# Two attention blocks around six windowed layers, then mixture of experts

A Trainium2 kernel in raw Bass, and a series of changes to it. Each change is traced through the code, then its result is given.

The kernel normalises four sequences of 512 tokens and runs them through an attention block, a seed normalisation, six layers of windowed attention with a gated feed-forward, a second attention block and a routed set of 16 experts. Each engine has its own instruction stream, and the compute engines loop over the batch; the residual streams stay in `xT` and `zT`, and matmul results pass through the eight banks of `bank`. Every layer normalisation is a chain through `ln_tensor`, `ln_vector` and `ln_scalar`, with one semaphore per link and k + 1 as its count in step k. `step_done` strings the steps together: a `tick` memset raises it to 1, every later step raises it by one at its end, and step k awaits k + 1. Within a step, further semaphores order each buffer and bank between the engines.

## The inputs

The reference program's inputs, by name, type and shape:

~~~text
L0_attn_x: float32 [4, 512, 128]
L0_attn_Wd_q_w: float32 [128, 64]
L0_attn_Wd_q_b: float32 [64]
L0_attn_Wu_q_w: float32 [64, 128]
L0_attn_Wu_q_b: float32 [128]
L0_attn_Wq_r_w: float32 [64, 128]
L0_attn_Wq_r_b: float32 [128]
L0_attn_Wk_r_w: float32 [128, 128]
L0_attn_Wk_r_b: float32 [128]
L0_attn_Wd_kv_w: float32 [128, 64]
L0_attn_Wd_kv_b: float32 [64]
L0_attn_Wu_k_w: float32 [64, 128]
L0_attn_Wu_k_b: float32 [128]
L0_attn_Wu_v_w: float32 [64, 128]
L0_attn_Wu_v_b: float32 [128]
L0_attn_Wo_w: float32 [128, 128]
L0_attn_Wo_b: float32 [128]
L0_ffn_Wqkv: float32 [6, 128, 3072]
L0_ffn_q_scale: float32 [6, 64]
L0_ffn_k_scale: float32 [6, 64]
L0_ffn_Wo: float32 [6, 1024, 128]
L0_ffn_ln_g: float32 [6, 128]
L0_ffn_ln_b: float32 [6, 128]
L0_ffn_W1: float32 [6, 128, 682]
L0_ffn_b1: float32 [6, 682]
L0_ffn_W2: float32 [6, 341, 128]
L0_ffn_b2: float32 [6, 128]
L1_attn_wq: float32 [128, 128]
L1_attn_bq: float32 [128]
L1_attn_wk: float32 [128, 128]
L1_attn_bk: float32 [128]
L1_attn_wv: float32 [128, 128]
L1_attn_bv: float32 [128]
L1_attn_wo: float32 [128, 128]
L1_attn_bo: float32 [128]
L1_ffn_gate_w: float32 [16, 128]
L1_ffn_w1: float32 [16, 128, 512]
L1_ffn_w2: float32 [16, 512, 128]
~~~

## The kernel

This version passes the check below. Parts that the changes do not touch are left out, as marked.

~~~python
from contextlib import ExitStack
import concourse.bass as bass
from concourse import mybir
import numpy as np
F32 = mybir.dt.float32
BF16 = mybir.dt.bfloat16
U32 = mybir.dt.uint32
I32 = mybir.dt.int32
ALU = mybir.AluOpType
ACT = mybir.ActivationFunctionType
AX = mybir.AxisListType
P = 128
BATCH, SEQ = 4, 512
TILES = SEQ // P
TOKENS = BATCH * SEQ
NT = TOKENS // P
EPS = 1e-5
AH, AD = 16, 8
UNITS = TILES * AH
PBUF = 4
DEPTH, LH, LD, WIN = 6, 16, 64, 32
PAIRS = LH // 2
INNER = LH * LD
FF = int(P * 4 * 2 / 3)
FCH = [(0, 128), (128, 128), (256, FF - 256)]
NEG = -1e30
NE, DFF = 16, 512
CAP = 160
HC = CAP // 2
SLOTS = NE * CAP
class Chain:
    def __init__(self, eng, sem, start):
        self.eng, self.sem, self.value = eng, sem, start
    def link(self, ins):
        ins.then_inc(self.sem, 1)
        self.value = self.value + 1
        self.eng.wait_ge(self.sem, self.value)
def build(nc, I, out):
    with ExitStack() as ctx:
        def sb(name, shape, dt=F32):
            return ctx.enter_context(nc.sbuf_tensor(name, shape, dt))
        def sem(name):
            return ctx.enter_context(nc.semaphore(name))
        bank = ctx.enter_context(nc.psum_tensor("bank", [P, 8, 512], F32))
# ... lines 45 to 83 left out
        xn = sb("xn", [P, SEQ])
        tick = sb("tick", [P, 1])
        eps = sb("eps", [P, 1])
        xs = sb("xs", [P, WIN + SEQ])
# ... lines 88 to 122 left out
        disp = nc.dram_tensor("dispatch_rows", (SLOTS + TOKENS, P), F32, kind="Internal").ap()
        yrow = nc.dram_tensor("expert_rows", (SLOTS, P), F32, kind="Internal").ap()
# ... lines 125 to 127 left out
        ln_mean, ln_c, ln_sq, ln_var, ln_r, ln_i, ln_out = (
            sem(n) for n in ("ln_mean", "ln_c", "ln_sq", "ln_var", "ln_r", "ln_i", "ln_out"))
        step_done = sem("step_done")
        a_lat, a_latc, a_q, a_k, a_v, a_vc = (sem(n) for n in ("a_lat", "a_latc", "a_q", "a_k", "a_v", "a_vc"))
        a_qf, a_kf, a_ch, a_rc = sem("a_qf"), sem("a_kf"), sem("a_ch"), sem("a_rc")
# ... lines 133 to 152 left out
        def settle(eng):
            eng.sem_inc(settled, 1)
        def ln_tensor(pe, k, src, b0, b1):
            pe.matmul(bank[:, b0, :], mean_w[:, :], src, start=True, stop=True).then_inc(ln_mean, 1)
            pe.wait_ge(ln_sq, k + 1)
            pe.matmul(bank[:, b1, :], mean_w[:, :], sqn[:, :], start=True, stop=True).then_inc(ln_var, 1)
        def ln_vector(dve, k, src, dst, b0, b1):
            dve.wait_ge(ln_mean, k + 1)
            dve.tensor_tensor(xc[:, :], src, bank[:, b0, :], ALU.subtract).then_inc(ln_c, 1)
            dve.wait_ge(ln_r, k + 1)
            dve.reciprocal(sqn[:, :], rstd[:, :]).then_inc(ln_i, 1)
            dve.wait_ge(ln_i, k + 1)
            dve.tensor_tensor(dst, xc[:, :], sqn[:, :], ALU.mult).then_inc(ln_out, 1)
        def ln_scalar(act, k, b1):
            act.wait_ge(ln_c, k + 1)
            act.activation(sqn[:, :], xc[:, :], ACT.Square).then_inc(ln_sq, 1)
            act.wait_ge(ln_var, k + 1)
            act.activation(rstd[:, :], bank[:, b1, :], ACT.Sqrt, bias=eps[:, 0:1]).then_inc(ln_r, 1)
# ... lines 171 to 176 left out
        def col(name):
            return I[name].rearrange("(p o) -> p o", o=1)
# ... lines 179 to 198 left out
        LOADED = 16 * (len(const_loads) + len(weight_loads))
        SEED, LAYER0, ATT1, MOE0 = BATCH, 2 * BATCH, (2 + DEPTH) * BATCH, (3 + DEPTH) * BATCH
        NIT = DEPTH * BATCH
        @block.sync
        def _(sp):
            sp.dma_start(ident[:, :], I["c_ident"]).then_inc(ld_x, 16)
            sp.dma_start(big[:, 0, :].rearrange("p (a d) -> p a d", d=P), xrows).then_inc(ld_x, 16)
            for dst, src in const_loads + weight_loads:
                sp.dma_start(dst, src).then_inc(ld_c, 16)
            sp.wait_ge(zeros_set, 1)
            for j in range(5):
                sp.dma_start(disp[j * 512:(j + 1) * 512, :].rearrange("(p r) d -> p (r d)", r=4),
                             oTl[:, 0, :]).then_inc(m_zero, 16)
            def load_layer(l, first):
                sp.wait_ge(l_v, l * (4 * TILES * BATCH))
                settle(sp)
                sp.wait_ge(l_qk, l * (TILES * BATCH))
                settle(sp)
                sp.dma_start(wqkv[:, :], I["L0_ffn_Wqkv"][l, :, :]).then_inc(ld_qkv, 16)
                sp.wait_ge(l_wo, l * BATCH)
                sp.dma_start(wol[:, :, :], I["L0_ffn_Wo"][l, :, :].rearrange("(a p) d -> p a d", p=P)).then_inc(ld_o, 16)
                if not first:
                    sp.wait_ge(step_done, l * BATCH + LAYER0 + 1)
                sp.dma_start(w1[:, :], I["L0_ffn_W1"][l, :, :]).then_inc(ld_f, 16)
                sp.dma_start(w2[:, 0:2, :], I["L0_ffn_W2"][l, 0:256, :].rearrange("(a p) d -> p a d", p=P)).then_inc(ld_f, 16)
                sp.dma_start(w2[0:FCH[2][1], 2, :], I["L0_ffn_W2"][l, 256:FF, :]).then_inc(ld_f, 16)
                for j, name in enumerate(("L0_ffn_ln_g", "L0_ffn_ln_b", "L0_ffn_b2")):
                    sp.dma_start(lb[:, j:j + 1], I[name][l, :].rearrange("(p o) -> p o", o=1)).then_inc(ld_f, 16)
                for j in range(6):
                    c0, n = FCH[j % 3]
                    c0 += FF * (j // 3)
                    sp.dma_start(lb[0:n, 3 + j:4 + j], I["L0_ffn_b1"][l, c0:c0 + n].rearrange("(p o) -> p o", o=1)).then_inc(ld_f, 16)
                for j, name in enumerate(("L0_ffn_q_scale", "L0_ffn_k_scale")):
                    sp.dma_start(qks[:, j, :], I[name][l, :].rearrange("(o d) -> o d", o=1).broadcast_to([P, LD])).then_inc(ld_f, 16)
            load_layer(0, True)
            with sp.Fori(1, DEPTH) as l:
                load_layer(l, False)
            for e in range(NE):
                if e >= 2:
                    sp.wait_ge(m_h, e - 1)
                    sp.wait_ge(m_y, e - 1)
                sp.dma_start(ew1[:, e % 2, :], I["L1_ffn_w1"][e]).then_inc(m_w[e % 2], 16)
                sp.dma_start(ew2[:, e % 2, :, :], I["L1_ffn_w2"][e].rearrange("(f p) d -> p f d", p=P)).then_inc(m_w[e % 2], 16)
            sp.wait_ge(m_fin, 4)
            sp.dma_start(out.rearrange("a (c p) d -> p (a c) d", p=P), fin).then_inc(m_out, 16)
            sp.wait_ge(m_out, 16)
        LDF = 14 * 16
        @block.gpsimd
        def _(pool):
# ... lines 248 to 253 left out
            with pool.Fori(0, DEPTH) as l:
                pool.wait_ge(l_tab, l * 3 + 3)
                settle(pool)
                with pool.Fori(0, BATCH) as b:
                    for i in range(TILES):
                        T = (l * BATCH + b) * TILES + i
# ... lines 260 to 281 left out
            for j in range(2):
                pool.wait_ge(m_yo[j], 16 * NE // 2)
            for i in range(NT):
                pool.indirect_dma_start(gat[:, i, :], None, yrow,
                                        bass.IndirectOffsetOnAxis(ap=idx[:, 1, i:i + 1], axis=0)).then_inc(m_g, 16)
        @block.tensor
        def _(pe):
            pe.wait_ge(ld_x, 32)
            xin = big[:, 0, :].rearrange("p (a d) -> p a d", d=P)
            for b in range(BATCH):
                for c in range(TILES):
                    t = pe.transpose(bank[:, b, c * P:(c + 1) * P], xin[:, b * TILES + c, :], ident[:, :])
                t.then_inc(x_tr, 1)
            pe.wait_ge(ld_c, LOADED)
            pe.wait_ge(x_in, BATCH)
            def attention(a):
                base = ATT1 if a else 0
                with pe.Fori(0, BATCH) as b:
                    k, n = base + b, a * BATCH + b
                    pe.wait_ge(step_done, k + 1)
                    ln_tensor(pe, k, xT[:, b, :], 0, 1)
                    pe.wait_ge(ln_out, k + 1)
                    if a == 0:
                        pe.matmul(bank[0:64, 2, :], wdq[:, :], xn[:, :], start=True, stop=True).then_inc(a_lat, 1)
                        pe.matmul(bank[0:64, 3, :], wdkv[:, :], xn[:, :], start=True, stop=True).then_inc(a_lat, 1)
                        pe.wait_ge(a_latc, 2 * n + 1)
                        pe.matmul(bank[:, 4, :], wuq[:, :], cq, start=True, stop=True)
                        pe.matmul(bank[:, 5, :], wqr[:, 0, :], cq, start=True, stop=True)
                        pe.matmul(bank[:, 6, :], wqr[:, 1, :], cq, start=True, stop=True).then_inc(a_q, 1)
                        pe.wait_ge(a_latc, 2 * n + 2)
                        pe.matmul(bank[:, 7, :], wuk[:, :], ckv, start=True, stop=True)
                        pe.matmul(bank[:, 2, :], wkr[:, 0, :], xn[:, :], start=True, stop=True)
                        pe.matmul(bank[:, 3, :], wkr[:, 1, :], xn[:, :], start=True, stop=True).then_inc(a_k, 1)
                        for c in range(TILES):
                            m = pe.matmul(bank[:, 0, c * P:(c + 1) * P], ckv[:, c * P:(c + 1) * P], wuv[:, :],
                                          start=True, stop=True)
                        m.then_inc(a_v, 1)
                    else:
                        pe.matmul(bank[:, 5, :], wq1[:, 0, :], xn[:, :], start=True, stop=True)
# ... lines 321 to 330 left out
                    def scores(u):
                        qt, h = divmod(u, AH)
                        g, j = divmod(h, 4)
                        if u >= 4:
                            pe.wait_ge(a_p, n * UNITS + u - 3)
                        pe.matmul(bank[:, u % 4, :], qm[32 * g:32 * g + 32, j, qt * P:(qt + 1) * P],
                                  kf[32 * g:32 * g + 32, :], start=True, stop=True,
                                  tile_position=(32 * g, 0)).then_inc(a_s, 1)
                    def turn(u):
                        pe.wait_ge(a_p, n * UNITS + u + 1)
                        if u >= 2:
                            pe.wait_ge(a_tc, n * UNITS + u - 1)
                        for c in range(TILES):
                            t = pe.transpose(bank[:, 4 + u % 2, c * P:(c + 1) * P],
                                             pr[:, u % PBUF, c * P:(c + 1) * P], ident[:, :])
                        t.then_inc(a_t, 1)
                    def weigh(u):
                        qt, h = divmod(u, AH)
                        pe.wait_ge(a_tc, n * UNITS + u + 1)
                        for c in range(TILES):
                            m = pe.matmul(bank[:, 6, h * AD:(h + 1) * AD], pT[:, u % 2, c * P:(c + 1) * P],
                                          va[:, c, h * AD:(h + 1) * AD], start=(c == 0), stop=(c == TILES - 1))
                        m.then_inc(a_pv, 1)
                        if h == AH - 1:
                            pe.wait_ge(a_on, n * TILES + qt + 1)
                            pe.transpose(bank[:, 7, qt * P:(qt + 1) * P], on[:, qt % 2, :], ident[:, :]).then_inc(a_ot, 1)
                    scores(0)
                    scores(1)
                    for u in range(UNITS):
                        if u + 2 < UNITS:
                            scores(u + 2)
                        turn(u)
                        if u >= 1:
                            weigh(u - 1)
                    weigh(UNITS - 1)
                    pe.wait_ge(a_otc, n + 1)
                    pe.matmul(bank[:, 0, :], wo[:, a, :], oT, start=True, stop=True).then_inc(a_wo, 1)
            attention(0)
            with pe.Fori(0, BATCH) as b:
                k = SEED + b
                pe.wait_ge(step_done, k + 1)
                ln_tensor(pe, k, xT[:, b, :], 0, 1)
            with pe.Fori(0, DEPTH) as l:
                pe.wait_ge(ld_qkv, l * 16 + 16)
                pe.wait_ge(ld_o, l * 16 + 16)
                pe.wait_ge(ld_f, l * LDF + LDF)
                settle(pe)
                with pe.Fori(0, BATCH) as b:
                    it = l * BATCH + b
                    k = LAYER0 + it
                    pe.wait_ge(step_done, k + 1)
                    pe.wait_ge(l_xs, 2 * it + 2)
                    def project(i):
                        T = it * TILES + i
                        if i >= 1:
                            pe.wait_ge(l_trc, 2 * T)
                        for c in range(4):
                            m = pe.matmul(bank[:, c, :], xs[:, WIN + i * P:WIN + (i + 1) * P],
                                          wqkv[:, c * 512:(c + 1) * 512], start=True, stop=True)
                        m.then_inc(l_qk, 1)
                        wv = wqkv[:, 2 * INNER:].rearrange("p (a r d) -> p r a d", r=2, d=LD)
                        for w in range(4):
                            if w >= 2:
                                pe.wait_ge(l_vc, 4 * T + w - 1)
                            s = i * P + w * WIN
                            for r in range(2):
                                m = pe.matmul(bank[64 * r:64 * r + 64, 4 + w % 2, :], xs[:, s:s + 2 * WIN],
                                              wv[:, r, :, :], start=True, stop=True)
                            m.then_inc(l_v, 1)
                    def turn_qk(i):
                        T = it * TILES + i
                        pe.wait_ge(l_yq, T + 1)
                        for c in range(PAIRS):
                            pe.transpose(bank[:, c // 4, (c % 4) * P:(c % 4 + 1) * P], rotB[:, c * P:(c + 1) * P], ident[:, :])
                        pe.wait_ge(l_yk, T + 1)
                        for c in range(PAIRS):
                            t = pe.transpose(bank[:, 2 + c // 4, (c % 4) * P:(c % 4 + 1) * P],
                                             rotB[:, INNER + c * P:INNER + (c + 1) * P], ident[:, :])
                        t.then_inc(l_tr, 1)
                    def scores(i):
                        T = it * TILES + i
# ... lines 412 to 428 left out
                    def turn_p(i):
                        T = it * TILES + i
                        pe.wait_ge(l_pn, T + 1)
                        if i + 1 < TILES:
                            pe.wait_ge(l_vc, 4 * T + 8)
                        else:
                            pe.wait_ge(l_vc, 4 * T + 4)
                        for c in range(PAIRS):
                            t = pe.transpose(bank[:, 4 + c // 4, (c % 4) * P:(c % 4 + 1) * P], sc[:, 2, c * P:(c + 1) * P], ident[:, :])
                        t.then_inc(l_pt, 1)
                    def weigh(i):
                        T = it * TILES + i
# ... lines 441 to 461 left out
                        m = pe.matmul(bank[:, 0, :], wol[:, c, :], oTl[:, c, :], start=(c == 0), stop=(c == PAIRS - 1))
                    m.then_inc(l_wo, 1)
                    pe.wait_ge(l_xf, 2 * it + 2)
                    ln_tensor(pe, k, xf[:, :], 1, 2)
                    pe.wait_ge(l_fn, it + 1)
                    for j in range(3):
                        c0, n = FCH[j]
                        pe.matmul(bank[0:n, 3 + j, :], w1[:, FF + c0:FF + c0 + n], xn[:, :], start=True, stop=True).then_inc(f_h, 1)
                        dst = (6, 7, 0)[j]
                        pe.matmul(bank[0:n, dst, :], w1[:, c0:c0 + n], xn[:, :], start=True, stop=True).then_inc(f_h, 1)
                    for j in range(3):
                        pe.wait_ge(f_hd, 3 * it + j + 1)
                        n = FCH[j][1]
                        m = pe.matmul(bank[:, 1, :], w2[0:n, j, :], hT[0:n, j, :], start=(j == 0), stop=(j == 2))
                    m.then_inc(f_y, 1)
            pe.wait_ge(x_sum, BATCH)
            attention(1)
            with pe.Fori(0, BATCH) as b:
                k = MOE0 + b
                pe.wait_ge(step_done, k + 1)
                ln_tensor(pe, k, xT[:, b, :], 0, 1)
            pe.wait_ge(step_done, MOE0 + BATCH + 1)
            zf = zT[:, :, :].rearrange("p b t -> p (b t)")
            for i in range(NT):
                m = pe.matmul(bank[:, 2, i * NE:(i + 1) * NE], zf[:, i * P:(i + 1) * P], gw[:, :], start=True, stop=True)
            m.then_inc(m_lg, 1)
            for i in range(NT):
                t = pe.transpose(bank[:, 3 + i // 4, (i % 4) * P:(i % 4 + 1) * P], zf[:, i * P:(i + 1) * P], ident[:, :])
            t.then_inc(m_tk, 1)
            pe.wait_ge(m_oh, 1)
            pe.matmul(bank[:, 7, 0:256], upper[:, :], rt[:, 3, :], start=True, stop=True)
            pe.matmul(bank[:, 0, 0:256], ones[:, :], rt[:, 3, :], start=True, stop=True).then_inc(m_cum, 1)
            pe.wait_ge(m_idx, 2)
            pe.wait_ge(m_tkc, 4)
            pe.wait_ge(m_xd, 16)
            def bring(e):
                if e >= 2:
                    pe.wait_ge(m_dc, e - 1)
                for c in range(2):
                    t = pe.transpose(bank[:, e % 2, c * HC:(c + 1) * HC], xd[:, 2 * e + c, :], ident[0:HC, 0:HC])
                t.then_inc(m_d, 1)
# ... lines 503 to 515 left out
                if e >= 2:
                    pe.wait_ge(m_yc, e - 1)
                for c in range(2):
                    for f in range(4):
                        m = pe.matmul(bank[0:HC, 4 + e % 2, c * P:(c + 1) * P], eh[:, e % 2, f // 2, f % 2, c * HC:(c + 1) * HC],
                                      ew2[:, e % 2, f, :], start=(f == 0), stop=(f == 3))
                m.then_inc(m_y, 1)
            pe.wait_ge(m_yc, NE)
            xflat = xT[:, :, :].rearrange("p b t -> p (b t)")
            for q in range(4):
                for i in range(4 * q, 4 * q + 4):
                    t = pe.transpose(bank[:, (6, 7, 0, 1)[q], (i % 4) * P:(i % 4 + 1) * P], xflat[:, i * P:(i + 1) * P], ident[:, :])
                t.then_inc(m_xo, 1)
        @block.scalar
        def _(act):
            def attention(a):
                base = ATT1 if a else 0
                with act.Fori(0, BATCH) as b:
                    k, n = base + b, a * BATCH + b
                    act.wait_ge(step_done, k + 1)
                    ln_scalar(act, k, 1)
                    if a == 0:
                        act.wait_ge(a_lat, 2 * n + 1)
                        act.activation(cq, bank[0:64, 2, :], ACT.Identity, bias=bias[0:64, 0:1]).then_inc(a_latc, 1)
                        act.wait_ge(a_lat, 2 * n + 2)
                        act.activation(ckv, bank[0:64, 3, :], ACT.Identity, bias=bias[0:64, 1:2]).then_inc(a_latc, 1)
                    act.wait_ge(a_v, n + 1)
                    act.activation(va[:, :, :], bank[:, 0, :].rearrange("p (c d) -> p c d", c=TILES), ACT.Copy).then_inc(a_vc, 1)
                    def copy_t(u):
                        act.wait_ge(a_t, n * UNITS + u + 1)
                        if u >= 2:
                            act.wait_ge(a_pv, n * UNITS + u - 1)
                        act.activation(pT[:, u % 2, :], bank[:, 4 + u % 2, :], ACT.Copy).then_inc(a_tc, 1)
                    for u in range(UNITS):
                        act.wait_ge(a_mx, n * UNITS + u + 1)
                        if u >= PBUF:
                            act.wait_ge(a_t, n * UNITS + u - PBUF + 1)
                        act.activation(pr[:, u % PBUF, :], bank[:, u % 4, :], ACT.Exp, bias=nmx[:, u:u + 1],
                                       accum_out=rsum[:, u:u + 1]).then_inc(a_p, 1)
                        if u >= 1:
                            copy_t(u - 1)
                    copy_t(UNITS - 1)
                    act.wait_ge(a_ot, (n + 1) * TILES)
                    act.activation(oT, bank[:, 7, :], ACT.Identity,
                                   bias=bias[:, 8 + 6 * a:9 + 6 * a]).then_inc(a_otc, 1)
            for b in range(BATCH):
                act.wait_ge(x_tr, b + 1)
                act.activation(xT[:, b, :], bank[:, b, :], ACT.Copy).then_inc(x_in, 1)
            act.wait_ge(ld_c, LOADED)
            act.wait_ge(init, 5)
            attention(0)
            act.wait_ge(m_zero, 5 * 16)
            with act.Fori(0, BATCH) as b:
                act.wait_ge(step_done, SEED + b + 1)
                ln_scalar(act, SEED + b, 1)
            with act.Fori(0, DEPTH) as l:
                act.wait_ge(ld_f, l * LDF + LDF)
                with act.Fori(0, BATCH) as b:
                    it = l * BATCH + b
                    k = LAYER0 + it
                    act.wait_ge(step_done, k + 1)
                    act.activation(xs[0:64, WIN:], zT[0:64, b, :], ACT.Copy).then_inc(l_xs, 1)
                    def squares(i):
                        T = it * TILES + i
                        act.wait_ge(l_qk, T + 1)
                        act.activation(sq, bank[:, 0:4, :].rearrange("p a t -> p (a t)"), ACT.Square).then_inc(l_sq, 1)
                        if i >= 2:
                            act.wait_ge(l_pv, T - 1)
                        for w in range(4):
                            act.wait_ge(l_v, 4 * T + w + 1)
                            act.activation(v2[:, i % 2, w, :], bank[:, 4 + w % 2, :], ACT.Copy).then_inc(l_vc, 1)
                    squares(0)
                    for i in range(TILES):
                        T = it * TILES + i
                        act.wait_ge(l_tr, T + 1)
                        act.activation(qT[:, i % 2, :, :], bank[:, 0:2, :].rearrange("p a (c t) -> p (a c) t", t=P), ACT.Copy).then_inc(l_trc, 1)
                        act.activation(kT[:, :, WIN + i * P:WIN + (i + 1) * P],
                                       bank[:, 2:4, :].rearrange("p a (c t) -> p (a c) t", t=P), ACT.Copy).then_inc(l_trc, 1)
                        act.wait_ge(l_e, T + 1)
                        act.activation(sc[:, 1, :], sc[:, 0, :], ACT.Exp, scale=8.0).then_inc(l_p, 1)
                        if i + 1 < TILES:
                            squares(i + 1)
                        act.wait_ge(l_pt, T + 1)
                        if i >= 1:
                            act.wait_ge(l_pv, T)
                        act.activation(sc[:, 3, :], bank[:, 4:6, :].rearrange("p a t -> p (a t)"), ACT.Copy).then_inc(l_ptc, 1)
                        act.wait_ge(l_pv, T + 1)
                        act.activation(oTl[:, :, i * P:(i + 1) * P],
                                       bank[:, 6:8, :].rearrange("p a (c t) -> p (a c) t", t=P), ACT.Copy).then_inc(l_oc, 1)
                    act.wait_ge(l_res, it + 1)
                    settle(act)
                    act.activation(xf[0:64, :], zT[0:64, b, :], ACT.Copy).then_inc(l_xf, 1)
                    ln_scalar(act, k, 2)
                    for j in range(3):
                        n = FCH[j][1]
                        act.wait_ge(f_h, 6 * it + 2 * j + 1)
                        act.activation(gates[0:n, j, :], bank[0:n, 3 + j, :], ACT.Gelu, bias=lb[0:n, 6 + j:7 + j]).then_inc(f_g, 1)
            attention(1)
            with act.Fori(0, BATCH) as b:
                act.wait_ge(step_done, MOE0 + b + 1)
                ln_scalar(act, MOE0 + b, 1)
            act.wait_ge(m_tk, 1)
            for q in range(4):
                act.activation(xtok[:, 4 * q:4 * q + 4, :], bank[:, 3 + q, :].rearrange("p (a d) -> p a d", d=P), ACT.Copy).then_inc(m_tkc, 1)
            act.wait_ge(m_sh, 1)
            act.activation(rt[:, 1, :], rt[:, 0, :], ACT.Exp).then_inc(m_ex, 1)
            for e in range(NE):
                act.wait_ge(m_h, e + 1)
                if e >= 2:
                    act.wait_ge(m_y, e - 1)
                for r in range(2):
                    act.activation(eh[:, e % 2, r, :, :], bank[:, 2 + r, 0:2 * CAP].rearrange("p (c t) -> p c t", c=2),
                                   ACT.Gelu_apprx_tanh).then_inc(m_hc, 1)
        def out_rows(dve, e):
            dve.wait_ge(m_y, e + 1)
            if e >= 2:
                dve.wait_ge(m_yo[e % 2], 16 * (e // 2))
            dve.tensor_copy(yo[:, e % 2, :, :], bank[0:HC, 4 + e % 2, 0:2 * P].rearrange("p (c d) -> p c d", c=2)).then_inc(m_yc, 1)
        @block.vector
        def _(dve):
            NEWTON = 2 + 3 * 3
            def inverse_root(ch, out, s):
                u = small[:, 5, :]
                ch.link(dve.tensor_scalar(s, s, 1e-24, None, ALU.max))
                ch.link(dve.tensor_scalar(out.bitcast(I32), s.bitcast(I32), -0.5, float(0x5F3759DF), ALU.mult, ALU.add))
                for _ in range(3):
                    ch.link(dve.scalar_tensor_tensor(out=u, in0=s, scalar=-0.5, in1=out, op0=ALU.mult, op1=ALU.mult))
                    ch.link(dve.tensor_tensor(u, u, out, ALU.mult))
                    ch.link(dve.scalar_tensor_tensor(out=out, in0=u, scalar=1.5, in1=out, op0=ALU.add, op1=ALU.mult))
            def attention(a):
                base = ATT1 if a else 0
                with dve.Fori(0, BATCH) as b:
                    k, n = base + b, a * BATCH + b
                    dve.wait_ge(step_done, k + 1)
                    ln_vector(dve, k, xT[:, b, :], xn[:, :], 0, 1)
                    ch = Chain(dve, a_ch, n * 7)
                    for which in range(2):
                        dve.wait_ge((a_q, a_k)[which], n + 1)
                        plain, swap, up = ((5, 6, 4), (2, 3, 7))[which]
                        c = (4 + 6 * a) + 2 * which
                        ch.link(dve.scalar_tensor_tensor(out=tA, in0=bank[:, plain, :], scalar=bias[:, c:c + 1],
                                                         in1=ropeC[:, a, :], op0=ALU.add, op1=ALU.mult))
                        ch.link(dve.scalar_tensor_tensor(out=tB, in0=bank[:, swap, :], scalar=bias[:, c + 1:c + 2],
                                                         in1=ropeS[:, a, :], op0=ALU.add, op1=ALU.mult))
                        dst = (qf, kf)[which]
                        if a == 0:
                            ch.link(dve.tensor_tensor(tA, tA, tB, ALU.add))
                            fin_op = dve.scalar_tensor_tensor(out=dst, in0=bank[:, up, :], scalar=bias[:, 2 + which:3 + which],
                                                              in1=tA, op0=ALU.add, op1=ALU.add)
                        else:
                            ch.link(dve.tensor_tensor(rstd[:, :], tA, tB, ALU.add))
                            fin_op = dve.tensor_copy(dst, rstd[:, :])
                        if which == 0:
                            ch.link(fin_op)
                            for j in range(4):
                                dve.tensor_scalar(qm[:, j, :], qf, headsel[:, a, j:j + 1], None, ALU.mult).then_inc(a_qf, 1)
                        else:
                            fin_op.then_inc(a_kf, 1)
                    for u in range(UNITS):
                        dve.wait_ge(a_s, n * UNITS + u + 1)
                        dve.tensor_reduce(nmx[:, u:u + 1], bank[:, u % 4, :], AX.X, ALU.max, negate=True).then_inc(a_mx, 1)
                        qt, h = divmod(u, AH)
                        if h == 2 and qt >= 1:
                            normalise(n, qt - 1)
                    normalise(n, TILES - 1)
                    dve.wait_ge(a_wo, n + 1)
                    dve.scalar_tensor_tensor(out=xT[:, b, :], in0=bank[:, 0, :], scalar=bias[:, 9 + 6 * a:10 + 6 * a],
                                             in1=xT[:, b, :], op0=ALU.add, op1=ALU.add).then_inc(step_done, 1)
            def normalise(n, qt):
                hs = slice(qt * AH, (qt + 1) * AH)
                dve.wait_ge(a_pv, n * UNITS + (qt + 1) * AH)
                dve.wait_ge(a_p, n * UNITS + (qt + 1) * AH)
                dve.reciprocal(rinv[:, hs], rsum[:, hs]).then_inc(a_rc, 1)
                dve.wait_ge(a_rc, n * TILES + qt + 1)
                if qt >= 2:
                    dve.wait_ge(a_ot, n * TILES + qt - 1)
                dve.tensor_tensor(on[:, qt % 2, :].rearrange("p (h d) -> p h d", d=AD),
                                  bank[:, 6, 0:P].rearrange("p (h d) -> p h d", d=AD),
                                  rinv[:, hs].unsqueeze(2).broadcast_to([P, AH, AD]), ALU.mult).then_inc(a_on, 1)
            dve.wait_ge(ld_c, LOADED)
            dve.wait_ge(x_in, BATCH)
            dve.tensor_copy(maskw[:, :], maskw_f[:, :]).then_inc(masks_set, 1)
            dve.tensor_copy(maskr[:, :], maskr_f[:, :]).then_inc(masks_set, 1)
            dve.wait_ge(init, 5)
            dve.wait_ge(masks_set, 2)
            dve.memset(tick[:, :], 0.0).then_inc(step_done, 1)
            attention(0)
            with dve.Fori(0, BATCH) as b:
                k = SEED + b
                dve.wait_ge(step_done, k + 1)
                ln_vector(dve, k, xT[:, b, :], zT[:, b, :], 0, 1)
                dve.wait_ge(ln_out, k + 1)
                dve.memset(tick[:, :], 0.0).then_inc(step_done, 1)
            with dve.Fori(0, DEPTH) as l:
                dve.wait_ge(ld_f, l * LDF + LDF)
                h = LD // 2
                qk2 = qks[:, :, :]
                dve.tensor_tensor(rotCl[:, :, :].rearrange("p c (a d) -> p c a d", a=2), rotC[:, :, :].rearrange("p c (a d) -> p c a d", a=2),
                                  qk2.unsqueeze(1).broadcast_to([P, TILES, 2, LD]), ALU.mult).then_inc(l_tab, 1)
                for lo in range(2):
                    o, s = (slice(0, h), slice(h, LD)) if lo == 0 else (slice(h, LD), slice(0, h))
                    dve.tensor_tensor(rotSl[:, :, :].rearrange("p c (a d) -> p c a d", a=2)[:, :, :, o],
                                      rotS[:, :, :].rearrange("p c (a d) -> p c a d", a=2)[:, :, :, o],
                                      qk2[:, :, s].unsqueeze(1).broadcast_to([P, TILES, 2, h]), ALU.mult).then_inc(l_tab, 1)
                dve.wait_ge(l_tab, l * 3 + 3)
                settle(dve)
                with dve.Fori(0, BATCH) as b:
                    it = l * BATCH + b
                    k = LAYER0 + it
                    dve.wait_ge(step_done, k + 1)
                    dve.tensor_copy(xs[64:P, WIN + 1:], zT[64:P, b, 0:SEQ - 1]).then_inc(l_xs, 1)
                    ch = Chain(dve, l_ch, it * ((4 + NEWTON) * TILES))
                    ss, nrm = small[:, 0, :], small[:, 1, :]
                    mx, den, rden = small[:, 2, 0:LH], small[:, 3, 0:LH], small[:, 4, 0:LH]
                    def rotate(i):
                        T = it * TILES + i
                        dve.wait_ge(l_sq, T + 1)
                        ch.link(dve.tensor_reduce(ss, sq.rearrange("p (h d) -> p h d", d=LD), AX.X, ALU.add))
                        inverse_root(ch, nrm, ss)
                        dve.tensor_tensor(qn.rearrange("p (h d) -> p h d", d=LD),
                                          bank[:, 0:4, :].rearrange("p a (h d) -> p (a h) d", d=LD),
                                          nrm.unsqueeze(2).broadcast_to([P, 2 * LH, LD]), ALU.mult).then_inc(l_qn, 1)
                        dve.wait_ge(l_qn, T + 1)
                        dve.tensor_tensor(rotA.rearrange("p (a h d) -> p a h d", a=2, h=LH), qn.rearrange("p (a h d) -> p a h d", a=2, h=LH),
                                          rotCl[:, i, :].rearrange("p (a d) -> p a d", a=2).unsqueeze(2).broadcast_to([P, 2, LH, LD]),
                                          ALU.mult).then_inc(l_ra, 1)
                        dve.wait_ge(l_ra, T + 1)
                        dve.wait_ge(l_rb, 2 * T + 2)
                        dve.tensor_tensor(rotB[:, 0:INNER], rotA[:, 0:INNER], rotB[:, 0:INNER], ALU.add).then_inc(l_yq, 1)
                    def softmax(i):
                        T = it * TILES + i
# ... lines 747 to 763 left out
                    dve.wait_ge(l_wo, it + 1)
                    dve.tensor_tensor(zT[:, b, :], bank[:, 0, :], zT[:, b, :], ALU.add).then_inc(l_res, 1)
                    dve.wait_ge(l_res, it + 1)
                    settle(dve)
                    dve.tensor_copy(xf[64:P, 1:], zT[64:P, b, 0:SEQ - 1]).then_inc(l_xf, 1)
                    dve.wait_ge(l_xf, 2 * it + 2)
                    ln_vector(dve, k, xf[:, :], sqn[:, :], 1, 2)
                    dve.wait_ge(ln_out, k + 1)
                    dve.tensor_scalar(xn[:, :], sqn[:, :], lb[:, 0:1], lb[:, 1:2], ALU.mult, ALU.add).then_inc(l_fn, 1)
                    for j in range(3):
                        n = FCH[j][1]
                        dve.wait_ge(f_h, 6 * it + 2 * j + 2)
                        dve.wait_ge(f_g, 3 * it + j + 1)
                        dve.scalar_tensor_tensor(out=hT[0:n, j, :], in0=bank[0:n, (6, 7, 0)[j], :], scalar=lb[0:n, 3 + j:4 + j],
                                                 in1=gates[0:n, j, :], op0=ALU.add, op1=ALU.mult).then_inc(f_hd, 1)
                    dve.wait_ge(f_y, it + 1)
                    dve.scalar_tensor_tensor(out=zT[:, b, :], in0=bank[:, 1, :], scalar=lb[:, 2:3],
                                             in1=zT[:, b, :], op0=ALU.add, op1=ALU.add).then_inc(step_done, 1)
            with dve.Fori(0, BATCH) as b:
                dve.wait_ge(step_done, ATT1 + 1)
                dve.tensor_tensor(xT[:, b, :], xT[:, b, :], zT[:, b, :], ALU.add).then_inc(x_sum, 1)
            dve.wait_ge(x_sum, BATCH)
            attention(1)
            with dve.Fori(0, BATCH) as b:
                k = MOE0 + b
                dve.wait_ge(step_done, k + 1)
                ln_vector(dve, k, xT[:, b, :], zT[:, b, :], 0, 1)
                dve.wait_ge(ln_out, k + 1)
                dve.memset(tick[:, :], 0.0).then_inc(step_done, 1)
            def g3(j):
                return rt[:, j, :].rearrange("p (i e) -> p i e", e=NE)
            def bc(v):
                return v.unsqueeze(2).broadcast_to([P, NT, NE])
            def per_e(j):
                return moe_c[:, j, :].unsqueeze(1).broadcast_to([P, NT, NE])
            mxl, mxv, sume, prob, s1, r1, keep, wgt = (rs[:, j, 0:NT] for j in range(8))
            ch = Chain(dve, m_ch, 0)
            dve.wait_ge(m_lg, 1)
            lg = bank[:, 2, 0:256].rearrange("p (i e) -> p i e", e=NE)
            ch.link(dve.tensor_reduce(mxl, lg, AX.X, ALU.max))
            dve.tensor_tensor(g3(0), lg, bc(mxl), ALU.subtract).then_inc(m_sh, 1)
            dve.wait_ge(m_sh, 1)
            ch.link(dve.scalar_tensor_tensor(out=g3(2), in0=g3(0), scalar=0.0, in1=per_e(0), op0=ALU.is_equal, op1=ALU.mult))
            ch.link(dve.tensor_reduce(mxv, g3(2), AX.X, ALU.max))
            dve.tensor_tensor(g3(3), g3(2), bc(mxv), ALU.is_equal).then_inc(m_oh, 1)
# ... lines 809 to 846 left out
def constants():
# ... lines 848 to 884 left out
    c["c_maskr"] = np.tile(np.concatenate([m, pad], 0), (1, PAIRS)).astype(f)
# ... lines 886 to 892 left out
def kernel(**inputs):
# ... lines 894 to 911 left out
    for name, v in a.items():
        arrays[f"in_{name}"] = v
        aps[name] = nc.dram_tensor(f"in_{name}", v.shape, mybir.dt.from_np(v.dtype), kind="ExternalInput").ap()
    out = nc.dram_tensor("out_0", (BATCH, SEQ, P), F32, kind="ExternalOutput").ap()
# ... lines 916 to 919 left out
~~~

## The check

Each version is built for the chip and then run in the instruction-level simulator with its race detector on. The run must end, and the outputs must be finite and agree with the reference within bounds. A version can fail by a data race (a PSUM bank conflict among them), a semaphore race, a deadlock, NaN or inf, wrong values, a read of memory that it has not written, or a refusal by the build. The simulator fills memory that was never written with NaN and refuses most reads of bytes that still belong to an earlier tile.

## Change 1, to the kernel above

~~~diff
--- before.py
+++ after.py
@@ -532,7 +532,7 @@
                 base = ATT1 if a else 0
                 with act.Fori(0, BATCH) as b:
                     k, n = base + b, a * BATCH + b
-                    act.wait_ge(step_done, k + 1)
+                    act.wait_ge(step_done, k)
                     ln_scalar(act, k, 1)
                     if a == 0:
                         act.wait_ge(a_lat, 2 * n + 1)
~~~

The change lowers by one the count of `step_done` that the scalar engine awaits at the head of each pass of `attention`. Two things are to be checked: whether the wait on `ln_c` in `ln_scalar` orders the write of `sqn` behind the previous step's last read of it, and whether the later writes of `cq`, `va` and `pT` stay behind the previous pass's reads.

With the first `tick` memset counted, `step_done` at k means that step k - 2 has ended. On the scalar engine no instruction stands between the lowered wait and `act.wait_ge(ln_c, k + 1)`. That count comes from the subtract in `ln_vector`, behind `dve.wait_ge(step_done, k + 1)` and `ln_mean`. The last read of `sqn` in step k - 1 is the multiply that raises `ln_out` or, ahead of k = 32, the `tensor_scalar` that raises `l_fn`. The tensor engine awaits either one before the matmuls that lead to that step's `step_done`, so the Square follows it.

`cq`, `va` and `pT` are written later on the scalar engine's in-order queue, so they too stand behind `ln_c` at k + 1. The previous pass reads them in matmuls that precede its `a_wo` matmul, and the Trainium skill, "TensorE: Matmul & The Clock Gate", states that matmuls complete in program order. `a_wo` gates the `xT` update that raises `step_done` to k + 1. All three writes therefore follow those reads.

Verdict: it passes the check.

Result: the version passed the check.

## Change 2, to the kernel above

~~~diff
--- before.py
+++ after.py
@@ -702,7 +702,7 @@
             attention(0)
             with dve.Fori(0, BATCH) as b:
                 k = SEED + b
-                dve.wait_ge(step_done, k + 1)
+                dve.wait_ge(step_done, k)
                 ln_vector(dve, k, xT[:, b, :], zT[:, b, :], 0, 1)
                 dve.wait_ge(ln_out, k + 1)
                 dve.memset(tick[:, :], 0.0).then_inc(step_done, 1)
@@ -722,7 +722,7 @@
                 with dve.Fori(0, BATCH) as b:
                     it = l * BATCH + b
                     k = LAYER0 + it
-                    dve.wait_ge(step_done, k + 1)
+                    dve.wait_ge(step_done, k)
                     dve.tensor_copy(xs[64:P, WIN + 1:], zT[64:P, b, 0:SEQ - 1]).then_inc(l_xs, 1)
                     ch = Chain(dve, l_ch, it * ((4 + NEWTON) * TILES))
                     ss, nrm = small[:, 0, :], small[:, 1, :]
~~~

The change lowers by one the count of `step_done` that the vector engine awaits in the seed loop and in the layer loop. Two things are to be checked: whether the wait on `ln_mean` in `ln_vector` orders the seed loop's reads of `xT` behind their writes, and whether the copy into `xs[64:P, WIN + 1:]` finds `zT[64:P, b, 0:SEQ - 1]` complete and `xs` no longer being read.

In the seed loop the first instruction behind the lowered wait is the subtract of `ln_vector`, which also follows `dve.wait_ge(ln_mean, k + 1)`. That count comes from the matmul the tensor engine issues after its unchanged `pe.wait_ge(step_done, k + 1)`. For k = 4 to 7 it awaits 5 to 8. The memset and the four passes of `attention(0)` make 5, so every write of `xT` has ended.

In the layer loop the copy awaits k = 8 + it, and step j ends at count j + 2. For l = 0, `zT[:, b, :]` comes from step 4 + b, which ends at 6 + b, under the awaited 8 + b. For later l it was last written by step k - 4, which ends at k - 2; step k - 1 writes another b.

`xs` is read in `project`. The last V matmul of a step brings `l_v` to 16 * it + 16, which the scalar engine awaits in `squares(3)` before its copy into `xf`. The vector engine passed `dve.wait_ge(l_xf, 2 * it + 2)` in that step, and matmuls complete in program order. The old reads are over.

Verdict: it passes the check.

Result: the version passed the check.

## Change 3, to the kernel above

~~~diff
--- before.py
+++ after.py
@@ -780,13 +780,13 @@
                     dve.scalar_tensor_tensor(out=zT[:, b, :], in0=bank[:, 1, :], scalar=lb[:, 2:3],
                                              in1=zT[:, b, :], op0=ALU.add, op1=ALU.add).then_inc(step_done, 1)
             with dve.Fori(0, BATCH) as b:
-                dve.wait_ge(step_done, ATT1 + 1)
+                dve.wait_ge(step_done, ATT1)
                 dve.tensor_tensor(xT[:, b, :], xT[:, b, :], zT[:, b, :], ALU.add).then_inc(x_sum, 1)
             dve.wait_ge(x_sum, BATCH)
             attention(1)
             with dve.Fori(0, BATCH) as b:
                 k = MOE0 + b
-                dve.wait_ge(step_done, k + 1)
+                dve.wait_ge(step_done, k)
                 ln_vector(dve, k, xT[:, b, :], zT[:, b, :], 0, 1)
                 dve.wait_ge(ln_out, k + 1)
                 dve.memset(tick[:, :], 0.0).then_inc(step_done, 1)
~~~

The change lowers by one the count of `step_done` that the vector engine awaits before adding `zT` to `xT` and in the `MOE0` loop. Two things are to be checked: whether the sum's read of `zT[:, b, :]` is ordered behind the last layer step's write for every `b`, and whether the `MOE0` loop's `ln_vector` reads `xT` only after `attention(1)` has written it.

`step_done` holds 1 after the `tick` memset and j + 2 once step j has ended. The last layer runs steps 28 to 31, whose final `scalar_tensor_tensor` writes `zT[:, 0, :]` to `zT[:, 3, :]` and raises the count to 30, 31, 32 and 33. `ATT1` is (2 + 6) * 4 = 32, so `dve.wait_ge(step_done, ATT1)` passes with step 31 still open. For b = 0, 1 and 2 the sum is ordered. For b = 3 it reads `zT[:, 3, :]`, and no wait between that write and the read covers it: `f_y` stands before the write.

Both are vector instructions, but the Trainium skill's page "VectorE: DVE Perf Modes" says that the drain after each vector instruction does not make such a read safe. The page also measured that one intervening vector instruction removes the stale read; three sums intervene here, so it is the check's rule that is broken.

In the `MOE0` loop `ln_vector` awaits `ln_mean` at k + 1, whose matmul follows `pe.wait_ge(step_done, k + 1)`, 37 for b = 0. `attention(1)` ends at 37, so `xT` is complete there.

Verdict: it fails with a data race.

Result: the version failed with a data race.

~~~text
RaceCondition: Single-core race (core 0)
READ(zT) without proper synchronization with prior op WRITE(zT) which is DVE instruction #2573, but this READ is only synchronized with DVE instructions through #2572.
Prior Instruction I-5955 : DVE TensorScalarPtr wait:S[f_y]>=R[DVE_tmp_5905] out=[dt.float32@zT_set:R[DVE_tmp_5911][[2048, 128], [1, 512]]] in=[dt.float32@bank_set+512:[[4096, 128], [1, 512]], dt.float32@lb_set+2:[[10, 128], [1, 1]], dt.float32@zT_set:R[DVE_tmp_5911][[2048, 128], [1, 512]]] op0=AluOpType.add reverse0=False op1=AluOpType.add reverse1=False apply_transpose=False is_tensor_scalar_addr=False is_scalar_tensor_tensor=True is_tensor_tensor_scan=False negate_second_output=False  update:S[step_done]++1
[cut]
~~~

## Change 4, on top of change 2

~~~diff
--- before.py
+++ after.py
@@ -612,7 +612,7 @@
                         act.activation(gates[0:n, j, :], bank[0:n, 3 + j, :], ACT.Gelu, bias=lb[0:n, 6 + j:7 + j]).then_inc(f_g, 1)
             attention(1)
             with act.Fori(0, BATCH) as b:
-                act.wait_ge(step_done, MOE0 + b + 1)
+                act.wait_ge(step_done, MOE0 + b)
                 ln_scalar(act, MOE0 + b, 1)
             act.wait_ge(m_tk, 1)
             for q in range(4):
@@ -646,7 +646,7 @@
                 base = ATT1 if a else 0
                 with dve.Fori(0, BATCH) as b:
                     k, n = base + b, a * BATCH + b
-                    dve.wait_ge(step_done, k + 1)
+                    dve.wait_ge(step_done, k)
                     ln_vector(dve, k, xT[:, b, :], xn[:, :], 0, 1)
                     ch = Chain(dve, a_ch, n * 7)
                     for which in range(2):
@@ -702,7 +702,7 @@
             attention(0)
             with dve.Fori(0, BATCH) as b:
                 k = SEED + b
-                dve.wait_ge(step_done, k)
+                dve.wait_ge(step_done, k + 1)
                 ln_vector(dve, k, xT[:, b, :], zT[:, b, :], 0, 1)
                 dve.wait_ge(ln_out, k + 1)
                 dve.memset(tick[:, :], 0.0).then_inc(step_done, 1)
@@ -722,7 +722,7 @@
                 with dve.Fori(0, BATCH) as b:
                     it = l * BATCH + b
                     k = LAYER0 + it
-                    dve.wait_ge(step_done, k)
+                    dve.wait_ge(step_done, k + 1)
                     dve.tensor_copy(xs[64:P, WIN + 1:], zT[64:P, b, 0:SEQ - 1]).then_inc(l_xs, 1)
                     ch = Chain(dve, l_ch, it * ((4 + NEWTON) * TILES))
                     ss, nrm = small[:, 0, :], small[:, 1, :]
~~~

The change restores the vector engine's `step_done` counts in the seed and layer loops, and lowers by one its count in `attention` and the scalar engine's in the `MOE0` loop. Two things are to be checked: whether the wait on `ln_mean` orders `ln_vector` in `attention` behind the previous step, and whether the wait on `ln_c` orders the scalar engine's write of `sqn` in the `MOE0` loop behind earlier reads.

In `attention` the vector engine now awaits k, and the next thing on its queue is `dve.wait_ge(ln_mean, k + 1)`, ahead of the subtract. The matmul that raises `ln_mean` to k + 1 stands behind the tensor engine's `pe.wait_ge(step_done, k + 1)`, the count at which step k - 1 ends. For k = 0 that count is 1, from the `tick` memset. For k = 32 it is 33, the end of the last layer step, and `dve.wait_ge(x_sum, BATCH)` still precedes `attention(1)`. The reads of `xT` and bank 0 and the write of `xc` stay behind the previous step.

In the `MOE0` loop the scalar engine awaits 36 + b and then `act.wait_ge(ln_c, k + 1)`, with nothing between. That increment is the vector engine's subtract, behind its own `dve.wait_ge(step_done, k + 1)`. The last read of `sqn` in step k - 1 raises `ln_out` to k. For b = 0 the tensor engine awaited that 36 inside the last attention pass; for b above 0 the vector engine awaited it before the `tick` memset. The Square follows both.

The seed and layer loops await k + 1, the end of the step before.

Verdict: it passes the check.

Result: the version passed the check.
